# A change to a kernel

A Trainium2 kernel in raw Bass. Each change is traced through the code before it is run; then its result is given, and at the end why.

## The inputs

From the reference program:

~~~python
kernel_name = 'mk_xattn_ffn_d1_seqx_r8_5c5219'
~~~

The reference program's inputs, by name, type and shape:

~~~text
x: float32 [1, 1024, 128]
ctx_1024: float32 [1, 6404, 128]
mask_BxS2_bf1: bool [1, 6404]
L0_xattn_Wq: float32 [128, 1024]
L0_xattn_Wk: float32 [128, 256]
L0_xattn_Wv: float32 [128, 256]
L0_xattn_Wo: float32 [1024, 128]
L0_xattn_rel_pos_bias: float32 [16, 384]
L0_ffn_weight: float32 [128, 128]
L0_ffn_aux_weight1: float32 [128, 128]
L0_ffn_aux_weight2: float32 [128, 128]
L0_ffn_bias: float32 [128]
~~~

## The kernel

This version passes the check below. Parts that the changes do not touch are left out, as marked.

~~~python
from contextlib import ExitStack
import concourse.bass as bass
from concourse import mybir
ALU = mybir.AluOpType
ACT = mybir.ActivationFunctionType
AX = mybir.AxisListType
F32 = mybir.dt.float32
F32R = mybir.dt.float32r
BF16 = mybir.dt.bfloat16
F16 = mybir.dt.float16
I32 = mybir.dt.int32
U8 = mybir.dt.uint8
P = 128
ROWS = 1024
KEYS = 6404
DM = 128
HEADS = 16
GROUPS = 4
REP = HEADS // GROUPS
D = 64
CLIP = 383
ALL_TILES = -(-KEYS // 256) * 2
KEYS_PAD = ALL_TILES * P
PAD_TILES = ALL_TILES - KEYS // P
TILES = -(-KEYS // P)
KEY_ITEMS = ALL_TILES // 2
QUERY_ITEMS = ROWS // P * 2
RING = 4
SPARE_PARTS = 6
assert TILES * P % SPARE_PARTS == 0 and 2 * SPARE_PARTS <= QUERY_ITEMS
ITEM = 2 * P
CTX_PART = 512
CTX_PARTS = KEYS_PAD // CTX_PART
# ... lines 34 to 42 stand in the diff
UNIT = 512
HALVES = ROWS // UNIT
BLOCKS = UNIT // P
VCOLS = 2 * D + 1
ONES = 2 * D
AMP = 2 ** 4
SCALE = float(AMP * AMP)
ROOT_PEN = float(2 ** 15)
PEN = ROOT_PEN * ROOT_PEN
TOP_HI, TOP_LO = float(2 ** 15), float(2 ** 4)
ROW_NEGMAX_HI, ROW_PEN, ROW_NEGMAX_LO = 64, 65, 96
EPS = 1e-5
# ... lines 55 to 58 left out
LOADS = -(-KEYS // LOAD)
LOAD_TILES = LOAD // P
FIRST_PIECE = 3
# ... lines 62 to 67 left out
LEAST = -3.0e38
# ... lines 69 to 82 left out
    far = iter([t for t in [*range(last, TILES), *range(last)] if t not in BAND[u]])
# ... lines 84 to 94 left out
    far = [(r, c) for c in [*range(FIRST_PIECE, PIECES), *range(FIRST_PIECE)] for r in range(BLOCKS)
           if not near_piece(u, r, c)]
    odd = [(r, c) for r, c in far if (r ^ 1, c) not in far]
    far = [piece for piece in far if piece not in odd]
    far = far[:BLOCKS] + odd + far[BLOCKS:]
    near = [(r, c) for c in range(FIRST_PIECE) for r in range(BLOCKS) if near_piece(u, r, c)]
    order, at = [], {}
    for j in range(TILES):
        for _ in range(2 if j == DOUBLE_J else 1):
# ... lines 104 to 114 left out
    far, joins = FAR[u][BLOCKS:], []
# ... lines 116 to 119 left out
        far = far[n:]
# ... lines 121 to 127 left out
TABLE = max([t * P + u * UNIT + UNIT for u in range(HALVES) for t in BAND[u]]
            + [ORDER[u][i][1] * PIECE + ORDER[u][i][0] * P + u * UNIT + PIECE for u in range(HALVES) for i in NEAR[u]])
# ... lines 130 to 152 left out
def attention(nc, ins, out):
    outer = ExitStack()
    with outer:
        scr = {"k": nc.dram_tensor("k_scr", [2, GROUPS * D, KEYS_PAD], F16, kind="Internal").ap(),
               "q": nc.dram_tensor("q_scr", [2, HEADS * D, ROWS], F16, kind="Internal").ap(),
               "bias": nc.dram_tensor("bias_scr", [HEADS, TABLE + P], F32, kind="Internal").ap(),
# ... lines 159 to 168 stand in the diff
        kcols = TILES * P
        self.hilo = ctx.enter_context(nc.sbuf_tensor("k_hilo", [P, kcols], F16))
        self.high = ctx.enter_context(nc.sbuf_tensor("k_high", [P, kcols], F16))
        self.seek = ctx.enter_context(nc.sbuf_tensor("k_seek", [P, kcols], F16))
        self.s_seek = [ctx.enter_context(nc.semaphore(f"a_ks{c}")) for c in range(LOADS)]
        self.s_scores = [ctx.enter_context(nc.semaphore(f"a_k{c}")) for c in range(LOADS)]
    def cols(self, c):
        return slice(c * LOAD, min((c + 1) * LOAD, TILES * P))
    def load_seek(self, sp, scr, g, c):
        sp.dma_start(self.seek[0:D, self.cols(c)], scr["k"][0, bass.ds(g * D, D), self.cols(c)]
                     ).then_inc(self.s_seek[c], 16)
    def load_scores(self, sp, scr, g, c):
        for part, to in enumerate((self.hilo[0:D, self.cols(c)], self.hilo[D:P, self.cols(c)])):
            sp.dma_start(to, scr["k"][part, bass.ds(g * D, D), self.cols(c)]
# ... lines 183 to 188 stand in the diff
    if role == "act":
        act.wait_ge(s_dve, base_dve + 6)
        act.activation(sd, var, ACT.Sqrt).then_inc(s_act, 1)
        return
    dve.tensor_reduce(mean, x, AX.X, ALU.add).then_inc(s_dve, 1)
    dve.wait_ge(s_dve, base_dve + 1)
    dve.tensor_scalar(mean, mean, -1.0 / DM, None, ALU.mult).then_inc(s_dve, 1)
    dve.wait_ge(s_dve, base_dve + 2)
    dve.tensor_tensor(xc, x, mean.unsqueeze(2).to_broadcast(wide), ALU.add).then_inc(s_dve, 1)
    dve.wait_ge(s_dve, base_dve + 3)
    dve.tensor_tensor(sq, xc, xc, ALU.mult).then_inc(s_dve, 1)
    dve.wait_ge(s_dve, base_dve + 4)
    dve.tensor_reduce(var, sq, AX.X, ALU.add).then_inc(s_dve, 1)
    dve.wait_ge(s_dve, base_dve + 5)
    dve.tensor_scalar(var, var, 1.0 / DM, EPS, ALU.mult, ALU.add).then_inc(s_dve, 1)
    dve.wait_ge(s_act, base_act + 1)
    dve.reciprocal(rs, sd).then_inc(s_dve, 1)
    dve.wait_ge(s_dve, base_dve + 7)
# ... lines 207 to 213 stand in the diff
        def sem(name):
            return ctx.enter_context(nc.semaphore(name))
        x = sb("x", [P, ROWS // P, DM], F32)
        xc = sb("xc", [P, ROWS // P, DM], F32)
        sq = sb("sq", [P, ROWS // P, DM], F32)
# ... lines 219 to 233 stand in the diff
        most = sb("most", [DM, 4], F32)
        weighed = sb("weighed", [DM, 3], F32)
        bound = sb("bound", [P, 3], F32)
        power = sb("power", [P, 2], F32)
        ratio = sb("ratio", [P, 4], F32)
# ... lines 239 to 278 stand in the diff
        s_v = sem("p_v")
        s_vh = sem("p_vh")
# ... lines 281 to 291 stand in the diff
            if value > 0:
                eng.wait_ge(sem_, value)
        def fill_of(n):
# ... lines 295 to 317 stand in the diff
                    early(n)
                if late is not None and n - ahead >= KEY_ITEMS:
# ... lines 320 to 335 stand in the diff
                    sp.dma_start(dst(part), src[:, :, 0:width]).then_inc(s_out[f % SLOTS], 16)
            def store_values(i):
                sp.wait_ge(s_vl, 2 * i + 2)
                sp.wait_ge(s_ones, 2 if i == KEY_ITEMS // 2 - 1 else 1)
# ... lines 340 to 422 stand in the diff
                after(pe, s_vl, v - 1)
                for t in range(2):
# ... lines 425 to 494 stand in the diff
                dve.tensor_tensor(weighed[:, 0:1], most[:, 0:1], most[:, 3:4], ALU.mult).then_inc(s_bnd, 1)
                dve.tensor_tensor(weighed[:, 1:2], most[:, 1:2], most[:, 3:4], ALU.mult).then_inc(s_bnd, 1)
                dve.tensor_scalar(weighed[:, 2:3], most[:, 2:3], 1.0, None, ALU.mult).then_inc(s_bnd, 1)
# ... lines 498 to 503 left out
                dve.tensor_tensor(ratio[:, 1:2], ratio[:, 0:1], bound[:, 2:3], ALU.mult).then_inc(s_scale, 1)
                dve.wait_ge(s_scale, 3)
                dve.tensor_scalar(ratio[:, 2:3].bitcast(I32), ratio[:, 1:2].bitcast(I32), 1, 0x7F800000,
                                  ALU.logical_shift_right, ALU.bitwise_and).then_inc(s_scale, 1)
                dve.wait_ge(s_scale, 4)
# ... lines 509 to 555 stand in the diff
                    after(act, s_vout[v // 2 % SLOTS], v // 2 // SLOTS * 16)
                src = v_ps[:, v % 2, :].rearrange("p (t g n) -> p g t n", t=2, n=D)
                to = vst[:, v // 2 % SLOTS, :, v % 2 * 2:v % 2 * 2 + 2, :]
                act.activation(to[:, :, :, D:2 * D], src, ACT.Copy).then_inc(s_vh, 1)
            def spare_rows(n):
                part = n - KEY_ITEMS
                if part < 2 * SPARE_PARTS:
                    to, cols = (keys.seek, keys.high)[part // SPARE_PARTS], TILES * P // SPARE_PARTS
                    cols = slice(part % SPARE_PARTS * cols, (part % SPARE_PARTS + 1) * cols)
                    act.activation(to[D:P, cols], mask_row[D:P, cols], ACT.Identity, scale=row_const[D:P, 0:1],
                                   bias=row_const[D:P, 1:2])
            def relative_bias():
                act.wait_ge(s_bias, 16)
# ... lines 569 to 640 stand in the diff
        s_copy = sem("a_copy")
        s_best = sem("a_best")
# ... lines 643 to 649 left out
        s_lo = sem("a_lo")
# ... lines 651 to 655 left out
        def after(eng, sem_, value):
            if value > 0:
                eng.wait_ge(sem_, value)
# ... lines 659 to 680 left out
        def _(sp):
# ... lines 682 to 686 left out
            def load_keys(g, before):
                for c in KEYS_FIRST.values() if before is None else KEYS_ORDER:
# ... lines 689 to 703 stand in the diff
                sp.dma_start(q_low[0:D, u, :], query(h, 1, u)).then_inc(s_q[u], 16)
            def sliding(src, h):
                row = src[h:h + 1, 0:TABLE]
                return bass.AP(row.tensor, row.offset, [[1, P], [1, TABLE]])
            def load_table(h, b):
# ... lines 709 to 721 stand in the diff
                load_query(h, 0)
                if new_group is not None:
# ... lines 724 to 736 stand in the diff
                load_head(h, h // REP if h % REP == 0 else None)
# ... lines 738 to 754 left out
        def _(pe):
# ... lines 756 to 815 left out
            def slot(h, s, more):
                groups = h // REP + 1
                if s + LAG < STEPS or more:
                    scores(*ahead(h, s), groups if s + LAG < STEPS else (h + 1) // REP + 1)
# ... lines 820 to 826 stand in the diff
            through_heads(slot)
        @block.scalar
        def _(act):
# ... lines 830 to 863 left out
            def slot(h, s, more):
                if s in (TILES - 1, STEPS - 1):
                    take_sums(h, s // TILES)
                if s + LAG < STEPS or more:
# ... lines 868 to 874 stand in the diff
            through_heads(slot)
        @block.vector
        def _(dve):
# ... lines 878 to 964 left out
            def slot(h, s, more):
# ... lines 966 to 975 left out
                elif s + LAG == STEPS:
# ... lines 977 to 994 stand in the diff
                low_parts(0, s)
            through_heads(slot)
        @block.gpsimd
        def _(pool):
# ... lines 999 to 1028 left out
        def sb(name, shape, dt):
            return ctx.enter_context(nc.sbuf_tensor(name, shape, dt))
        def sem(name):
            return ctx.enter_context(nc.semaphore(name))
# ... lines 1033 to 1036 left out
        xc = sb("fxc", [P, NB, DM], F32)
        sq = sb("fsq", [P, NB, DM], F32)
        st = sb("fst", [P, 4, NB], F32)
        res = sb("res", [P, NB, DM], F32)
        ident = sb("fident", [P, P], F32)
        wo = sb("wo", [P, NE, DM], F32)
        w = sb("w", [DM, 3, DM], F32)
        bias = sb("bias", [DM, 1], F32)
# ... lines 1045 to 1059 left out
        s_ln = sem("f_ln")
        s_sqrt = sem("f_sqrt")
        s_x1 = sem("f_x1")
        s_res = sem("f_res")
        s_out = sem("f_out")
# ... lines 1065 to 1067 left out
        def normalise(eng, e, done):
            cols = attn[:, :, e * P:(e + 1) * P].rearrange("p r (h n) -> p r h n", h=2)
            eng.tensor_tensor(cols, cols, den[:, :, 2 * e:2 * e + 2].unsqueeze(3).to_broadcast([P, NB, 2, D]),
                              ALU.mult).then_inc(done, 1)
# ... lines 1072 to 1179 left out
    ins = dict(aps)
    attention(nc, ins, aps["out"])
def kernel(x, ctx_1024, mask_BxS2_bf1, L0_xattn_Wq, L0_xattn_Wk, L0_xattn_Wv, L0_xattn_Wo,
# ... lines 1183 to 1188 left out
    ctxT = np.zeros((DM, KEYS_PAD), f32)
# ... lines 1190 to 1192 left out
    mask_col = mask.reshape(-1, P).T
    expo = (np.arange(0, D, 2, dtype=f32) / f32(D)).astype(np.float64)
    inv = (f32(1) / (10000.0 ** expo).astype(f32)).astype(f32)
    inv = np.repeat(inv, 2)[None, :]
# ... lines 1197 to 1203 stand in the diff
    row_const[ROW_PEN, 0], row_const[ROW_PEN, 1] = ROOT_PEN, -ROOT_PEN
    row_const[[ROW_NEGMAX_HI, ROW_NEGMAX_LO], 1] = TOP_HI, TOP_LO
# ... lines 1206 to 1218 stand in the diff
    arrays = {"in_" + k: np.ascontiguousarray(v) for k, v in arrays.items()}
    nc = bacc.Bacc("TRN2", target_bir_lowering=False, num_devices=1)
    aps = {k[3:]: nc.dram_tensor(k, v.shape, mybir.dt.from_np(v.dtype), kind="ExternalInput").ap()
           for k, v in arrays.items()}
    aps["out"] = nc.dram_tensor("out", (P, ROWS // P, DM), F32, kind="ExternalOutput").ap()
# ... lines 1224 to 1226 left out
~~~

## The check

Each version is built for the chip and then run in the instruction-level simulator with its race detector on. The run must end, and the outputs must be finite and agree with the reference within bounds. A version can fail by a data race, a semaphore race, a deadlock, NaN or inf, wrong values, a read of memory that it has not written, or a refusal by the build. The simulator fills memory that was never written with NaN and refuses most reads of bytes that still belong to an earlier tile.

## Change 1, to the kernel above

~~~diff
--- before.py
+++ after.py
@@ -34,9 +34,10 @@
 FILL = 4
 SLOTS = 3
 KEY_FILLS = -(-KEY_ITEMS // FILL)
-TABLE_STARTS = (0, 12, 26, 40)
-TABLE_TILES = [slice(lo, hi) for lo, hi in zip(TABLE_STARTS, TABLE_STARTS[1:] + (ALL_TILES,))]
-MASK_BEFORE = {0: (0,), 2: (1,), 8: (2,), 15: (3,)}
+TERMS = 3
+TABLES = 4
+DVE_NORMALISES = {2: (0, 1), 11: (4, 5), 15: (6, 7)}
+POOL_NORMALISES = {4: 2, 6: 3, 18: 8}
 VALUES_AT = {}
 for _v in range(KEY_ITEMS):
     VALUES_AT.setdefault(1 + _v * (QUERY_ITEMS - 1) // KEY_ITEMS, []).append(_v)
@@ -159,10 +160,11 @@
                "v": nc.dram_tensor("v_scr", [GROUPS, P, ALL_TILES * VCOLS], F16, kind="Internal").ap()}
         v_scale = outer.enter_context(nc.sbuf_tensor("v_scale", [P, 1], F32))
         keys = Keys(nc, outer)
-        project(nc, ins, scr, v_scale, keys)
+        seeking = Seeking(nc, outer)
+        project(nc, ins, scr, v_scale, keys, seeking)
         attn = outer.enter_context(nc.sbuf_tensor("attn", [P, ROWS // P, HEADS * D], F32))
         den = outer.enter_context(nc.sbuf_tensor("den", [P, ROWS // P, HEADS], F32))
-        attend(nc, ins, scr, v_scale, keys, attn, den)
+        attend(nc, scr, v_scale, keys, seeking, attn, den)
         finish(nc, ins, attn, den, out)
 class Keys:
     def __init__(self, nc, ctx):
@@ -183,6 +185,17 @@
                          ).then_inc(self.s_scores[c], 16)
         sp.dma_start(self.high[0:D, self.cols(c)], scr["k"][0, bass.ds(g * D, D), self.cols(c)]
                      ).then_inc(self.s_scores[c], 16)
+class Seeking:
+    def __init__(self, nc, ctx):
+        self.q_seek = ctx.enter_context(nc.sbuf_tensor("q_seek", [P, HALVES, UNIT], F16))
+        self.negmax = ctx.enter_context(nc.sbuf_tensor("negmax", [P, BLOCKS, P], F16))
+        self.near_top = ctx.enter_context(nc.sbuf_tensor("near_top", [P, HALVES, BLOCKS, FIRST_PIECE + 1], F32))
+        self.ident_h = ctx.enter_context(nc.sbuf_tensor("ident_h", [P, P], F16))
+        self.keep = ctx.enter_context(nc.sbuf_tensor("keep", [P, TILES], F32))
+        self.s_qs = [ctx.enter_context(nc.semaphore(f"a_qs{u}")) for u in range(HALVES)]
+    def load(self, sp, scr, h, u):
+        sp.dma_start(self.q_seek[0:D, u, :], scr["q"][0, bass.ds(h * D, D), u * UNIT:(u + 1) * UNIT]
+                     ).then_inc(self.s_qs[u], 16)
 def layer_norm(dve, act, x, xc, sq, st, s_dve, s_act, base_dve, base_act, factor, role):
     mean, var, sd, rs = (st[:, i, :] for i in range(4))
     wide = x.shape
@@ -207,7 +220,7 @@
     dve.tensor_scalar(rs, rs, factor, None, ALU.mult).then_inc(s_dve, 1)
     dve.wait_ge(s_dve, base_dve + 8)
     dve.tensor_tensor(xc, xc, rs.unsqueeze(2).to_broadcast(wide), ALU.mult).then_inc(s_dve, 1)
-def project(nc, ins, scr, v_scale, keys):
+def project(nc, ins, scr, v_scale, keys, seeking):
     with ExitStack() as ctx:
         def sb(name, shape, dt):
             return ctx.enter_context(nc.sbuf_tensor(name, shape, dt))
@@ -219,15 +232,15 @@
         st = sb("st", [P, 4, ROWS // P], F32)
         xT = sb("xT", [DM, ROWS], F32)
         ident = sb("ident", [P, P], F32)
-        wk = sb("wk", [DM, GROUPS * D], F32)
+        wk = sb("wk", [DM, 2, GROUPS * D], F32)
         wv = sb("wv", [DM, GROUPS * D], F32)
-        wq = sb("wq", [DM, HEADS * D], F32)
-        cos_q = sb("cos_q", [P, ROWS // P, D], F32)
-        sin_q = sb("sin_q", [P, ROWS // P, D], F32)
-        cos_k = sb("cos_k", [P, ALL_TILES, D], F32)
-        sin_k = sb("sin_k", [P, ALL_TILES, D], F32)
-        mask_in = sb("mask_in", [P, ALL_TILES], U8)
-        maskf = sb("maskf", [P, ALL_TILES], F32)
+        wq = sb("wq", [DM, 2, HEADS * D], F32)
+        cos_q = sb("cos_q", [P, ROWS], F32)
+        sin_q = sb("sin_q", [P, ROWS], F32)
+        tab_k = sb("tab_k", [P, TABLES, 2, CTX_PART], F32)
+        mask_row = sb("mask_row", [P, KEYS_PAD], U8)
+        mask_b = sb("mask_b", [P, KEYS_PAD], BF16)
+        mask_col = sb("mask_col", [P, ALL_TILES], U8)
         valid = sb("valid", [P, PAD_TILES], F32)
         ctxT = sb("ctxT", [DM, KEYS_PAD], F32)
         largest = sb("largest", [DM, CTX_PARTS], F32)
@@ -239,40 +252,44 @@
         k_scale = sb("k_scale", [P, 1], F32)
         q_scale = sb("q_scale", [P, 1], F32)
         ones = sb("ones", [P, P], F32)
-        t_cos = sb("t_cos", [P, 2, 512], F32)
-        t_sin = sb("t_sin", [P, 2, 512], F32)
-        rot = sb("rot", [P, 2, 512], F32)
+        t_cos = sb("t_cos", [P, TERMS, 512], F32)
+        t_sin = sb("t_sin", [P, TERMS, 512], F32)
+        rot = sb("rot", [P, TERMS, 512], F32)
         parts = sb("parts", [P, SLOTS, 2, FILL * 512], F16)
         vst = sb("vst", [P, SLOTS, GROUPS, 4, VCOLS], F16)
-        prod = ctx.enter_context(nc.psum_tensor("prod", [P, 2, 512], F32))
-        turned = ctx.enter_context(nc.psum_tensor("turned", [P, 2, 512], F32))
-        mask_row = sb("mask_row", [P, TILES * P], U8)
-        row_const = sb("p_row_const", [P, 3], F32)
+        row_const = sb("row_const", [P, 3], F32)
+        bias = sb("p_bias", [HEADS, TABLE + P], F32)
+        far = sb("p_far", [HEADS, 1], F32)
+        straight = ctx.enter_context(nc.psum_tensor("straight", [P, 2, 512], F32))
+        swapped = ctx.enter_context(nc.psum_tensor("swapped", [P, 2, 512], F32))
         v_ps = ctx.enter_context(nc.psum_tensor("v_ps", [P, 2, 512], F32))
         x_ps = ctx.enter_context(nc.psum_tensor("x_ps", [P, 2, 4, P], F32))
         s_x = sem("p_x")
         s_mask = sem("p_mask")
+        s_maskb = sem("p_maskb")
         s_w = sem("p_w")
+        s_wsw = sem("p_wsw")
         s_spare = sem("p_spare")
-        s_tab = [sem(f"p_tab{i}") for i in range(len(TABLE_TILES))]
+        s_tab = [sem(f"p_tab{i}") for i in range(TABLES)]
         s_late = sem("p_late")
+        s_valid = sem("p_valid")
         s_ctx = [sem(f"p_ctx{i}") for i in range(CTX_PARTS)]
         s_ln = sem("p_ln")
         s_sqrt = sem("p_sqrt")
         s_xT = sem("p_xT")
         s_xTs = sem("p_xTs")
-        s_maskf = sem("p_maskf")
         s_masked = sem("p_masked")
         s_ones_f = sem("p_ones_f")
         s_big = sem("p_big")
         s_bnd = sem("p_bnd")
         s_scale = sem("p_scale")
+        s_wk = sem("p_wk")
+        s_wq = sem("p_wq")
         s_wv = sem("p_wv")
         s_bmm = sem("p_bmm")
         s_proj = sem("p_proj")
         s_terms = sem("p_terms")
         s_rot = sem("p_rot")
-        s_turn = sem("p_turn")
         s_hi = sem("p_hi")
         s_lo = sem("p_lo")
         s_out = [sem(f"p_out{i}") for i in range(SLOTS)]
@@ -281,11 +298,10 @@
         s_vl = sem("p_vl")
         s_ones = sem("p_ones")
         s_vout = [sem(f"p_vout{i}") for i in range(SLOTS)]
-        bias = sb("p_bias", [HEADS, TABLE + P], F32)
-        far = sb("p_far", [HEADS, 1], F32)
         s_bias = sem("p_bias_in")
         s_rel = sem("p_rel")
         s_bout = sem("p_bout")
+        s_set = sem("p_set")
         k_dst = scr["k"].rearrange("part (pair p) k -> part p pair k", p=P)
         q_dst = scr["q"].rearrange("part (pair p) k -> part p pair k", p=P)
         def after(eng, sem_, value):
@@ -295,23 +311,14 @@
             return n // FILL if n < KEY_ITEMS else KEY_FILLS + (n - KEY_ITEMS) // FILL
         def query_of(n):
             i = n - KEY_ITEMS
-            return i // FILL % 2 * FILL + i % FILL, i // (2 * FILL)
+            return i // (2 * FILL) * FILL + i % FILL, i // FILL % 2
         def stored(n):
-            f = fill_of(n)
-            slot = parts[:, f % SLOTS]
+            slot = parts[:, fill_of(n) % SLOTS]
             if n < KEY_ITEMS:
-                return slot.rearrange("p part (pair n) -> p part pair n", pair=2)[
-                    :, :, :, n % FILL * ITEM:(n % FILL + 1) * ITEM]
-            return slot.rearrange("p part (pair n) -> p part pair n", pair=4)[
-                :, :, :, (n - KEY_ITEMS) % FILL * P:((n - KEY_ITEMS) % FILL + 1) * P]
-        def turned_of(n):
-            return turned[:, n % 2, :].rearrange("p (pair n) -> p pair n", pair=2 if n < KEY_ITEMS else 4)
-        def key_items(early, ahead=0, late=None):
-            for n in range(KEY_ITEMS + ahead):
-                if n < KEY_ITEMS:
-                    early(n)
-                if late is not None and n >= ahead:
-                    late(n - ahead)
+                first = n % 2 * 1024 + n // 2 % 2 * CTX_PART
+            else:
+                first = (n - KEY_ITEMS) % FILL * UNIT
+            return slot[:, :, first:first + 512]
         def with_values(early, ahead, late, value):
             for n in range(KEY_ITEMS, KEY_ITEMS + QUERY_ITEMS + ahead):
                 if n < KEY_ITEMS + QUERY_ITEMS:
@@ -320,16 +327,17 @@
                     late(n - ahead)
                 for v in VALUES_AT.get(n - KEY_ITEMS, []):
                     value(v)
+        wide = [P, ROWS // P, DM]
         block = ctx.enter_context(nc.Block())
         @block.sync
         def _(sp):
             def load_context(c):
                 cols = slice(c * CTX_PART, (c + 1) * CTX_PART)
                 sp.dma_start(ctxT[:, cols], ins["ctxT"][:, cols]).then_inc(s_ctx[c], 16)
-            def load_tables(i):
-                tiles = TABLE_TILES[i]
-                sp.dma_start(cos_k[:, tiles, :], ins["cos_k"][:, tiles, :]).then_inc(s_tab[i], 16)
-                sp.dma_start(sin_k[:, tiles, :], ins["sin_k"][:, tiles, :]).then_inc(s_tab[i], 16)
+            def load_tables(c):
+                cols = slice(c * CTX_PART, (c + 1) * CTX_PART)
+                sp.dma_start(tab_k[:, c % TABLES, 0, :], ins["cos_k"][:, cols]).then_inc(s_tab[c % TABLES], 16)
+                sp.dma_start(tab_k[:, c % TABLES, 1, :], ins["sin_k"][:, cols]).then_inc(s_tab[c % TABLES], 16)
             def store(f, dst, width):
                 for part in range(2):
                     src = parts[:, f % SLOTS, part, :].rearrange("p (a n) -> p a n", a=dst(part).shape[1])
@@ -340,83 +348,74 @@
                 cols = slice(i * 4 * VCOLS, (i + 1) * 4 * VCOLS)
                 sp.dma_start(scr["v"].rearrange("g p n -> p g n")[:, :, cols],
                              vst[:, i % SLOTS].rearrange("p g t n -> p g (t n)")).then_inc(s_vout[i % SLOTS], 16)
+            def stored_fill(f):
+                sp.wait_ge(s_out[f % SLOTS], 32 * (f // SLOTS + 1))
             def queries(n):
                 i = n - KEY_ITEMS
                 if i < LOADS:
                     keys.load_seek(sp, scr, 0, LOAD_ORDER[i])
-                elif i < 2 * LOADS:
-                    keys.load_scores(sp, scr, 0, i - LOADS)
                 if i % FILL == FILL - 1:
                     sp.wait_ge(s_lo, n + 1)
-                    r, half = query_of(n)
-                    u = r // FILL
-                    store(fill_of(n), lambda part: q_dst[part, :, half * 4:(half + 1) * 4, u * UNIT:(u + 1) * UNIT], UNIT)
+                    pair, u = query_of(n)
+                    first = pair // FILL * FILL
+                    store(fill_of(n), lambda part: q_dst[part, :, first:first + FILL, u * UNIT:(u + 1) * UNIT], UNIT)
+                if i % FILL == 1 and i // FILL in (1, 2):
+                    u = i // FILL - 1
+                    stored_fill(KEY_FILLS + u)
+                    seeking.load(sp, scr, 0, u)
             def values(v):
                 if v % 2 == 1:
                     store_values(v // 2)
+            sp.dma_start(mask_row[:, :], ins["mask_row"].to_broadcast([P, KEYS_PAD])).then_inc(s_mask, 16)
+            sp.dma_start(wk[:, :, :], ins["wk"]).then_inc(s_w, 16)
+            sp.dma_start(wv[:, :], ins["wv"]).then_inc(s_w, 16)
+            for c in range(CTX_PARTS):
+                load_context(c)
+                if c == 6:
+                    sp.dma_start(wq[:, 0, :], ins["wq"][:, 0, :]).then_inc(s_w, 16)
+            for c in range(TABLES):
+                load_tables(c)
             sp.dma_start(x[:, :, :], ins["x"]).then_inc(s_x, 16)
             sp.dma_start(ident[:, :], ins["ident"]).then_inc(s_x, 16)
-            sp.dma_start(wk[:, :], ins["wk"]).then_inc(s_w, 16)
-            sp.dma_start(wv[:, :], ins["wv"]).then_inc(s_w, 16)
-            sp.dma_start(wq[:, :], ins["wq"]).then_inc(s_w, 16)
-            sp.dma_start(mask_in[:, :], ins["mask_col"]).then_inc(s_mask, 16)
-            for c in range(4):
-                load_context(c)
-            load_tables(0)
-            for c in range(4, CTX_PARTS):
-                load_context(c)
-            for i in range(1, len(TABLE_TILES)):
-                load_tables(i)
+            sp.dma_start(wq[:, 1, :], ins["wq"][:, 1, :]).then_inc(s_wsw, 16)
             sp.dma_start(bias[:, :], ins["bias_ext"]).then_inc(s_bias, 16)
             sp.dma_start(row_const[:, :], ins["row_const"]).then_inc(s_spare, 16)
-            sp.dma_start(mask_row[D:P, :], ins["mask_row"][:, 0:TILES * P].to_broadcast([D, TILES * P])
-                         ).then_inc(s_spare, 16)
-            sp.dma_start(cos_q[:, :, :], ins["cos_q"]).then_inc(s_late, 16)
-            sp.dma_start(sin_q[:, :, :], ins["sin_q"]).then_inc(s_late, 16)
-            sp.dma_start(valid[:, :], ins["valid"]).then_inc(s_late, 16)
+            sp.dma_start(mask_col[:, :], ins["mask_col"]).then_inc(s_spare, 16)
+            sp.dma_start(cos_q[:, :], ins["cos_q"]).then_inc(s_late, 16)
+            sp.dma_start(sin_q[:, :], ins["sin_q"]).then_inc(s_late, 16)
+            sp.dma_start(valid[:, :], ins["valid"]).then_inc(s_valid, 16)
             for f in range(KEY_FILLS):
+                for c in range(2 * f, min(2 * f + 2, CTX_PARTS)):
+                    if c + TABLES < CTX_PARTS:
+                        sp.wait_ge(s_terms, 2 * c + 2)
+                        load_tables(c + TABLES)
                 first, last = f * FILL, min((f + 1) * FILL, KEY_ITEMS)
                 sp.wait_ge(s_lo, last)
                 store(f, lambda part: k_dst[part, :, :, first * ITEM:last * ITEM], (last - first) * ITEM)
-            for slot in range(SLOTS):
-                sp.wait_ge(s_out[slot], 32 * len(range(slot, KEY_FILLS, SLOTS)))
+            for f in range(KEY_FILLS - SLOTS, KEY_FILLS):
+                stored_fill(f)
             sp.wait_ge(s_rel, 2)
             sp.dma_start(scr["bias"], bias[:, :]).then_inc(s_bout, 16)
             with_values(queries, 0, None, values)
             sp.wait_ge(s_bout, 16)
+            for f in range(fill_of(KEY_ITEMS + QUERY_ITEMS - 1) - SLOTS + 1, fill_of(KEY_ITEMS + QUERY_ITEMS - 1) + 1):
+                stored_fill(f)
             for slot in range(SLOTS):
-                sp.wait_ge(s_out[slot], 32 * len(range(slot, fill_of(KEY_ITEMS + QUERY_ITEMS - 1) + 1, SLOTS)))
                 sp.wait_ge(s_vout[slot], 16 * len(range(slot, KEY_ITEMS // 2, SLOTS)))
         @block.tensor
         def _(pe):
+            def both(n, w, cols, moving):
+                after(pe, s_terms, n - 1)
+                pe.matmul(straight[:, n % 2, :], w[:, 0, cols], moving, start=True, stop=True)
+                pe.matmul(swapped[:, n % 2, :], w[:, 1, cols], moving, start=True, stop=True).then_inc(s_proj, 1)
             def project_keys(n):
-                pe.wait_ge(s_ctx[n * ITEM // CTX_PART], 16)
-                after(pe, s_terms, n - 1)
-                for t in range(2):
-                    mm = pe.matmul(prod[:, n % 2, t * 256:(t + 1) * 256], ctxT[:, n * ITEM + t * P:n * ITEM + (t + 1) * P],
-                                   wk[:, :], start=True, stop=True)
-                mm.then_inc(s_proj, 1)
-            def transpose_keys(n):
-                pe.wait_ge(s_rot, n + 1)
-                after(pe, s_lo, n - 1)
-                for pair in range(2):
-                    for t in range(2):
-                        mm = pe.transpose(turned[:, n % 2, (pair * 2 + t) * P:(pair * 2 + t + 1) * P],
-                                          rot[:, n % 2, t * 256 + pair * P:t * 256 + (pair + 1) * P],
-                                          ident[:, :])
-                mm.then_inc(s_turn, 1)
+                c, pair = n // 2, n % 2
+                if pair == 0:
+                    pe.wait_ge(s_masked, c + 1)
+                both(n, wk, slice(pair * P, (pair + 1) * P), ctxT[:, c * CTX_PART:(c + 1) * CTX_PART])
             def project_queries(n):
-                r, half = query_of(n)
-                pe.wait_ge(s_terms, n - 1)
-                pe.matmul(prod[:, n % 2, :], xT[:, r * P:(r + 1) * P], wq[:, half * 512:(half + 1) * 512],
-                          start=True, stop=True).then_inc(s_proj, 1)
-            def transpose_queries(n):
-                pe.wait_ge(s_rot, n + 1)
-                pe.wait_ge(s_lo, n - 1)
-                for pair in range(4):
-                    cols = slice(pair * P, (pair + 1) * P)
-                    mm = pe.transpose(turned[:, n % 2, cols], rot[:, n % 2, cols], ident[:, :])
-                mm.then_inc(s_turn, 1)
+                pair, u = query_of(n)
+                both(n, wq, slice(pair * P, (pair + 1) * P), xT[:, u * UNIT:(u + 1) * UNIT])
             def project_values(v):
                 if v == 0:
                     pe.wait_ge(s_wv, 1)
@@ -425,70 +424,54 @@
                     mm = pe.matmul(v_ps[:, v % 2, t * 256:(t + 1) * 256], ctxT[:, v * ITEM + t * P:v * ITEM + (t + 1) * P],
                                    wv[:, :], start=True, stop=True)
                 mm.then_inc(s_v, 1)
-            pe.wait_ge(s_w, 48)
-            pe.wait_ge(s_x, 32)
-            project_keys(0)
-            project_keys(1)
             pe.wait_ge(s_ones_f, 1)
             pe.wait_ge(s_bnd, 7)
             pe.matmul(x_ps[:, 0, 0, 0:3], ones[:, :], weighed[:, :], start=True, stop=True).then_inc(s_bmm, 1)
-            transpose_keys(0)
-            for n in range(2, KEY_ITEMS + 1):
-                if n < KEY_ITEMS:
-                    project_keys(n)
-                transpose_keys(n - 1)
+            pe.wait_ge(s_wk, 1)
+            for n in range(KEY_ITEMS):
+                project_keys(n)
+            pe.wait_ge(s_x, 32)
             pe.wait_ge(s_ln, 9)
             pe.wait_ge(s_scale, 1)
             for r in range(ROWS // P):
                 pe.transpose(x_ps[:, r // 4, r % 4, :], xc[:, r, :], ident[:, :]).then_inc(s_xT, 1)
+            pe.wait_ge(s_wq, 1)
             pe.wait_ge(s_xTs, 2)
-            with_values(project_queries, 1, transpose_queries, project_values)
+            with_values(project_queries, 0, None, project_values)
         @block.vector
         def _(dve):
-            def terms(n, shape, cos, sin):
+            def terms(n, cos, sin):
                 dve.wait_ge(s_proj, n + 1)
-                after(dve, s_rot, n - 1)
-                def view(t):
-                    if len(shape) == 3:
-                        return t.rearrange("p (h n) -> p h n", n=D)
-                    return t.rearrange("p (t g n) -> p t g n", g=GROUPS, n=D)
-                src, to = view(prod[:, n % 2, :]), view(t_sin[:, n % 2, :])
-                dve.tensor_tensor(view(t_cos[:, n % 2, :]), src, cos.to_broadcast(shape), ALU.mult)
-                half = shape[:-1] + [D // 2]
-                lead = (slice(None),) * (len(shape) - 1)
-                for a, b in ((0, 1), (1, 0)):
-                    at = lead + (slice(a * D // 2, (a + 1) * D // 2),)
-                    other = lead + (slice(b * D // 2, (b + 1) * D // 2),)
-                    mm = dve.tensor_tensor(to[at], src[other], sin[at].to_broadcast(half), ALU.mult)
-                mm.then_inc(s_terms, 1)
+                after(dve, s_rot, n - TERMS + 1)
+                dve.tensor_tensor(t_cos[:, n % TERMS, :], straight[:, n % 2, :], cos, ALU.mult)
+                dve.tensor_tensor(t_sin[:, n % TERMS, :], swapped[:, n % 2, :], sin, ALU.mult).then_inc(s_terms, 1)
             def key_terms(n):
-                if n * 2 in TABLE_STARTS:
-                    dve.wait_ge(s_masked, 2 * TABLE_STARTS.index(n * 2) + 2)
-                tiles = slice(n * 2, n * 2 + 2)
-                terms(n, [P, 2, GROUPS, D], cos_k[:, tiles, :].unsqueeze(2), sin_k[:, tiles, :].unsqueeze(2))
+                c = n // 2
+                if n % 2 == 0:
+                    dve.wait_ge(s_tab[c % TABLES], 32 * (c // TABLES + 1))
+                terms(n, tab_k[:, c % TABLES, 0, :], tab_k[:, c % TABLES, 1, :])
             def query_terms(n):
-                r, half = query_of(n)
-                terms(n, [P, HEADS // 2, D], cos_q[:, r:r + 1, :], sin_q[:, r:r + 1, :])
+                _, u = query_of(n)
+                cols = slice(u * UNIT, (u + 1) * UNIT)
+                terms(n, cos_q[:, cols], sin_q[:, cols])
             def low(n):
                 dve.wait_ge(s_hi, n + 1)
                 to = stored(n)
-                scale = k_scale if n < KEY_ITEMS else q_scale
-                dve.scalar_tensor_tensor(out=to[:, 1], in0=turned_of(n), scalar=scale[:, :], in1=to[:, 0],
-                                         op0=ALU.mult, op1=ALU.subtract).then_inc(s_lo, 1)
+                dve.tensor_tensor(to[:, 1], rot[:, n % TERMS, :], to[:, 0], ALU.subtract).then_inc(s_lo, 1)
             def value_low(v):
                 dve.wait_ge(s_vh, v + 1)
                 src = v_ps[:, v % 2, :].rearrange("p (t g n) -> p g t n", t=2, n=D)
                 to = vst[:, v // 2 % SLOTS, :, v % 2 * 2:v % 2 * 2 + 2, :]
                 dve.tensor_tensor(to[:, :, :, 0:D], src, to[:, :, :, D:2 * D], ALU.subtract).then_inc(s_vl, 1)
             def scales():
+                dve.wait_ge(s_w, 48)
+                for i, w in enumerate((wk[:, 0, :], wv[:, :], wq[:, 0, :])):
+                    dve.tensor_reduce(most[:, i:i + 1], w, AX.X, ALU.max, apply_absolute_value=True
+                                      ).then_inc(s_bnd, 1)
                 for c in range(CTX_PARTS):
-                    dve.wait_ge(s_ctx[c], 16)
+                    dve.wait_ge(s_masked, c + 1)
                     dve.tensor_reduce(largest[:, c:c + 1], ctxT[:, c * CTX_PART:(c + 1) * CTX_PART], AX.X, ALU.max,
                                       apply_absolute_value=True).then_inc(s_big, 1)
-                dve.wait_ge(s_w, 48)
-                for i, w in enumerate((wk, wv, wq)):
-                    dve.tensor_reduce(most[:, i:i + 1], w[:, :], AX.X, ALU.max, apply_absolute_value=True
-                                      ).then_inc(s_bnd, 1)
                 dve.wait_ge(s_big, CTX_PARTS)
                 dve.tensor_reduce(most[:, 3:4], largest[:, :], AX.X, ALU.max).then_inc(s_bnd, 1)
                 dve.wait_ge(s_bnd, 4)
@@ -509,47 +492,62 @@
                 dve.tensor_scalar(k_scale[:, :], ratio[:, 2:3], 2.0 ** 64, float(AMP), ALU.mult, ALU.mult
                                   ).then_inc(s_scale, 1)
                 dve.wait_ge(s_scale, 5)
+                dve.tensor_scalar(wk[:, :, :], wk[:, :, :], k_scale[:, :], None, ALU.mult).then_inc(s_wk, 1)
                 dve.reciprocal(ratio[:, 3:4], k_scale[:, :]).then_inc(s_scale, 1)
                 dve.wait_ge(s_scale, 6)
                 dve.tensor_scalar(q_scale[:, :], ratio[:, 3:4], SCALE, None, ALU.mult).then_inc(s_scale, 1)
                 dve.tensor_scalar(power[:, 0:1].bitcast(I32), bound[:, 1:2].bitcast(I32), 0x7F800000, None,
                                   ALU.bitwise_and).then_inc(s_scale, 1)
+            def normalise(step):
+                mean, var, sd, rs = (st[:, i, :] for i in range(4))
+                dve.wait_ge(*((s_x, 32) if step == 0 else (s_sqrt, 1) if step == 6 else (s_ln, step)))
+                if step == 0:
+                    mm = dve.tensor_reduce(mean, x[:, :, :], AX.X, ALU.add)
+                elif step == 1:
+                    mm = dve.tensor_scalar(mean, mean, -1.0 / DM, None, ALU.mult)
+                elif step == 4:
+                    mm = dve.tensor_reduce(var, sq[:, :, :], AX.X, ALU.add)
+                elif step == 5:
+                    mm = dve.tensor_scalar(var, var, 1.0 / DM, EPS, ALU.mult, ALU.add)
+                elif step == 6:
+                    mm = dve.reciprocal(rs, sd)
+                else:
+                    mm = dve.tensor_scalar(rs, rs, float(D) ** -0.5, None, ALU.mult)
+                mm.then_inc(s_ln, 1)
+            def late_scales():
                 dve.wait_ge(s_scale, 8)
                 dve.tensor_scalar(power[:, 1:2], power[:, 0:1], 2.0 ** -14, None, ALU.mult).then_inc(s_scale, 1)
                 dve.wait_ge(s_scale, 9)
                 dve.reciprocal(v_scale[:, :], power[:, 1:2]).then_inc(s_scale, 1)
                 dve.wait_ge(s_scale, 10)
                 dve.tensor_scalar(wv[:, :], wv[:, :], v_scale[:, :], None, ALU.mult).then_inc(s_wv, 1)
+                dve.wait_ge(s_wsw, 16)
+                dve.tensor_scalar(wq[:, :, :], wq[:, :, :], q_scale[:, :], None, ALU.mult).then_inc(s_wq, 1)
             dve.memset(ones[:, :], 1.0).then_inc(s_ones_f, 1)
-            dve.wait_ge(s_mask, 16)
-            dve.tensor_copy(maskf[:, :], mask_in[:, :]).then_inc(s_maskf, 1)
-            dve.wait_ge(s_x, 32)
-            layer_norm(dve, None, x[:, :, :], xc[:, :, :], sq[:, :, :], st, s_ln, s_sqrt, 0, 0,
-                       float(D) ** -0.5, "dve")
-            key_terms(0)
-            key_terms(1)
             scales()
-            for n in range(2, KEY_ITEMS + 2):
+            for n in range(KEY_ITEMS + 2):
                 if n < KEY_ITEMS:
                     key_terms(n)
-                low(n - 2)
+                if n >= 2:
+                    low(n - 2)
+                if n == 4:
+                    late_scales()
+                for step in DVE_NORMALISES.get(n, ()):
+                    normalise(step)
             for half in range(2):
                 dve.wait_ge(s_xT, 4 * (half + 1))
                 dve.tensor_copy(xT[:, half * 512:(half + 1) * 512].rearrange("p (r n) -> p r n", r=4),
                                 x_ps[:, half]).then_inc(s_xTs, 1)
-            dve.wait_ge(s_late, 48)
+            dve.wait_ge(s_late, 32)
             with_values(query_terms, 2, low, value_low)
         @block.scalar
         def _(act):
             def high(n):
-                act.wait_ge(s_turn, n + 1)
-                if n == 0:
-                    act.wait_ge(s_scale, 7)
+                act.wait_ge(s_rot, n + 1)
                 f = fill_of(n)
                 if n % FILL == 0 or n >= KEY_ITEMS and (n - KEY_ITEMS) % FILL == 0:
                     after(act, s_out[f % SLOTS], f // SLOTS * 32)
-                scale = k_scale if n < KEY_ITEMS else q_scale
-                act.activation(stored(n)[:, 0], turned_of(n), ACT.Copy, scale=scale[:, :]).then_inc(s_hi, 1)
+                act.activation(stored(n)[:, 0], rot[:, n % TERMS, :], ACT.Copy).then_inc(s_hi, 1)
             def value_high(v):
                 act.wait_ge(s_v, v + 1)
                 if v % 2 == 0:
@@ -569,72 +567,88 @@
                 act.activation(far[:, :], bias[:, 0:1], ACT.Copy, scale=-SCALE).then_inc(s_rel, 1)
                 act.wait_ge(s_rel, 1)
                 act.activation(bias[:, :], bias[:, :], ACT.Identity, scale=SCALE, bias=far[:, :]).then_inc(s_rel, 1)
-            layer_norm(None, act, x[:, :, :], xc[:, :, :], sq[:, :, :], st, s_ln, s_sqrt, 0, 0, 1.0, "act")
+            def seeking_constants():
+                act.wait_ge(s_spare, 32)
+                act.activation(seeking.q_seek[D:P, :, :], mask_row[D:P, 0:ROWS].rearrange("p (u n) -> p u n", u=HALVES),
+                               ACT.Identity, scale=0.0, bias=row_const[D:P, 2:3])
+                act.activation(seeking.keep[:, :], mask_col[:, 0:TILES], ACT.Copy)
+                act.wait_ge(s_x, 32)
+                act.activation(seeking.ident_h[:, :], ident[:, :], ACT.Copy)
+            act.wait_ge(s_mask, 16)
+            for c in range(CTX_PARTS):
+                cols = slice(c * CTX_PART, (c + 1) * CTX_PART)
+                act.activation(mask_b[:, cols], mask_row[:, cols], ACT.Copy).then_inc(s_maskb, 1)
             for n in range(KEY_ITEMS):
+                if n == 2:
+                    seeking_constants()
+                if n == KEY_ITEMS // 2 + 4:
+                    layer_norm(None, act, x[:, :, :], xc[:, :, :], sq[:, :, :], st, s_ln, s_sqrt, 0, 0, 1.0, "act")
                 if n == KEY_ITEMS - 3:
                     relative_bias()
                 high(n)
-            act.wait_ge(s_spare, 32)
             with_values(spare_rows, 2, high, value_high)
         @block.gpsimd
         def _(pool):
-            def mask_tables(i):
-                tiles = TABLE_TILES[i]
-                pool.wait_ge(s_tab[i], 32)
-                for tab in (cos_k, sin_k):
-                    pool.tensor_tensor(tab[:, tiles, :], tab[:, tiles, :], maskf[:, tiles].unsqueeze(2).to_broadcast(
-                        [P, tiles.stop - tiles.start, D]), ALU.mult).then_inc(s_masked, 1)
+            mean, rs = st[:, 0, :], st[:, 3, :]
+            def normalise(step):
+                pool.wait_ge(s_ln, step)
+                if step == 2:
+                    mm = pool.tensor_tensor(xc[:, :, :], x[:, :, :], mean.unsqueeze(2).to_broadcast(wide), ALU.add)
+                elif step == 3:
+                    mm = pool.tensor_tensor(sq[:, :, :], xc[:, :, :], xc[:, :, :], ALU.mult)
+                else:
+                    mm = pool.tensor_tensor(xc[:, :, :], xc[:, :, :], rs.unsqueeze(2).to_broadcast(wide), ALU.mult)
+                mm.then_inc(s_ln, 1)
             def rotate(n):
                 pool.wait_ge(s_terms, n + 1)
-                after(pool, s_turn, n - 1)
-                pool.tensor_tensor(rot[:, n % 2, :], t_cos[:, n % 2, :], t_sin[:, n % 2, :], ALU.add
+                after(pool, s_lo, n - TERMS + 1)
+                pool.tensor_tensor(rot[:, n % TERMS, :], t_cos[:, n % TERMS, :], t_sin[:, n % TERMS, :], ALU.add
                                    ).then_inc(s_rot, 1)
             pool.memset(vst[:, :, :, :, ONES], 1.0).then_inc(s_ones, 1)
-            pool.wait_ge(s_maskf, 1)
+            pool.memset(seeking.negmax[:, :, :], 0.0).then_inc(s_set, 1)
+            pool.memset(seeking.near_top[:, :, :, :], LEAST).then_inc(s_set, 1)
+            pool.wait_ge(s_set, 2)
+            pool.memset(seeking.negmax[:, :, ROW_PEN], ROOT_PEN).then_inc(s_set, 1)
+            for c in range(CTX_PARTS):
+                pool.wait_ge(s_ctx[c], 16)
+                pool.wait_ge(s_maskb, c + 1)
+                cols = slice(c * CTX_PART, (c + 1) * CTX_PART)
+                pool.tensor_tensor(ctxT[:, cols], ctxT[:, cols], mask_b[:, cols], ALU.mult).then_inc(s_masked, 1)
             for n in range(KEY_ITEMS + QUERY_ITEMS):
-                for i in MASK_BEFORE.get(n, ()):
-                    mask_tables(i)
                 rotate(n)
-            pool.wait_ge(s_late, 48)
+                if n in POOL_NORMALISES:
+                    normalise(POOL_NORMALISES[n])
+            pool.wait_ge(s_valid, 16)
             last = KEY_ITEMS // 2 - 1
             pool.wait_ge(s_vout[last % SLOTS], 16 * (last // SLOTS))
             for g in range(GROUPS):
                 mm = pool.tensor_copy(vst[:, last % SLOTS, g, 4 - PAD_TILES:4, ONES], valid[:, :])
             mm.then_inc(s_ones, 1)
-def attend(nc, ins, scr, v_scale, keys, attn, den):
+def attend(nc, scr, v_scale, keys, seeking, attn, den):
     with ExitStack() as ctx:
         def sb(name, shape, dt):
             return ctx.enter_context(nc.sbuf_tensor(name, shape, dt))
         def sem(name):
             return ctx.enter_context(nc.semaphore(name))
         k_hilo, k_high, k_seek = keys.hilo, keys.high, keys.seek
+        q_seek, negmax, near_top = seeking.q_seek, seeking.negmax, seeking.near_top
+        ident_h, keep, s_qs = seeking.ident_h, seeking.keep, seeking.s_qs
         s_ks, s_k = keys.s_seek, keys.s_scores
         values = sb("values", [P, TILES, VCOLS], F16)
         table = sb("table", [P, 2, TABLE], F32)
         q_hihi = sb("q_hihi", [P, HALVES, UNIT], F16)
         q_low = sb("q_low", [P, HALVES, UNIT], F16)
-        q_seek = sb("q_seek", [P, HALVES, UNIT], F16)
         prob = sb("prob", [P, P_BUFS, UNIT], F32)
         prob_lo = sb("prob_lo", [P, P_BUFS, UNIT], BF16)
         seen = sb("seen", [P, SEEN_BUFS, 2, PIECE], BF16)
         near_sum = sb("near_sum", [P, 2, PIECE], BF16)
-        near_top = sb("near_top", [P, HALVES, BLOCKS, FIRST_PIECE + 1], F32)
         best = sb("best", [P, HALVES, BLOCKS, PIECE], BF16)
         top = sb("top", [P, 2, BLOCKS], F32)
-        negmax = sb("negmax", [P, BLOCKS, P], F16)
-        ident = sb("aident", [P, P], F32)
-        ident_h = sb("ident_h", [P, P], F16)
-        row_const = sb("row_const", [P, 3], F32)
-        mask_col = sb("mask_col", [P, ALL_TILES], U8)
-        keep = sb("keep", [P, TILES], F32)
         o_sb = sb("o_sb", [P, HALVES, BLOCKS, VCOLS], F32)
         s_ps = ctx.enter_context(nc.psum_tensor("s_ps", [P, S_BUFS, 512], F32))
         a_ps = ctx.enter_context(nc.psum_tensor("a_ps", [P, A_BUFS, 512], F32))
         o_ps = ctx.enter_context(nc.psum_tensor("o_ps", [P, 2, 512], F32))
-        s_c = sem("a_c")
-        s_set = sem("a_set")
         s_val = [sem(f"a_val{c}") for c in range(LOADS)]
-        s_qs = [sem("a_qs0"), sem("a_qs1")]
         s_q = [sem("a_q0"), sem("a_q1")]
         s_tab = sem("a_tab")
         s_seek = sem("a_seek")
@@ -689,15 +703,14 @@
                     lo, hi = c * LOAD_TILES, min((c + 1) * LOAD_TILES, TILES)
                     if before is not None:
                         sp.wait_ge(s_sc, before + KEYS_USED[c])
-                        keys.load_scores(sp, scr, g, c)
+                    keys.load_scores(sp, scr, g, c)
+                    if before is not None:
                         sp.wait_ge(s_pv, before + KEYS_USED[c])
                     sp.dma_start(values[:, lo:hi, :],
                                  scr["v"][g, :, lo * VCOLS:hi * VCOLS].rearrange("p (t n) -> p t n", n=VCOLS)
                                  ).then_inc(s_val[c], 16)
             def query(h, part, u):
                 return scr["q"][part, bass.ds(h * D, D), u * UNIT:(u + 1) * UNIT]
-            def load_seek(h, u):
-                sp.dma_start(q_seek[0:D, u, :], query(h, 0, u)).then_inc(s_qs[u], 16)
             def load_query(h, u):
                 sp.dma_start(q_hihi[0:D, u, :], query(h, 0, u)).then_inc(s_q[u], 16)
                 sp.dma_start(q_hihi[D:P, u, :], query(h, 0, u)).then_inc(s_q[u], 16)
@@ -709,13 +722,13 @@
                 sp.dma_start(table[:, b, :], sliding(scr["bias"], h)).then_inc(s_tab, 16)
             def load_head(h, new_group):
                 sp.wait_ge(s_seek, (h * 2 - 1) * SEEKS)
-                load_seek(h, 0)
+                seeking.load(sp, scr, h, 0)
                 sp.wait_ge(s_pv, (h - 1) * STEPS + 1)
                 load_table(h, h % 2)
                 if new_group is not None:
                     load_seek_keys(new_group, RELOAD_ORDER[:-1], (h * 2 - 1) * SEEKS)
                 sp.wait_ge(s_seek, h * 2 * SEEKS)
-                load_seek(h, 1)
+                seeking.load(sp, scr, h, 1)
                 if new_group is not None:
                     load_seek_keys(new_group, RELOAD_ORDER[-1:])
                 sp.wait_ge(s_sc, h * STEPS - TILES)
@@ -724,13 +737,8 @@
                     load_keys(new_group, h * STEPS - TILES)
                 sp.wait_ge(s_sc, h * STEPS)
                 load_query(h, 1)
-            sp.dma_start(row_const[:, :], ins["row_const"]).then_inc(s_c, 16)
-            load_seek(0, 0)
-            sp.dma_start(ident[:, :], ins["ident"]).then_inc(s_c, 16)
-            sp.dma_start(mask_col[:, :], ins["mask_col"]).then_inc(s_c, 16)
             load_table(0, 0)
             load_query(0, 0)
-            load_seek(0, 1)
             load_keys(0, None)
             load_query(0, 1)
             for h in range(1, HEADS):
@@ -820,7 +828,6 @@
                 for h2, u, j in searched(h, s, more):
                     seek(h2, u, j, h2 // REP + 1, more or j < ROW_STEP)
                 products(h, s, groups)
-            pe.wait_ge(s_set, 7)
             first_search(lambda h, u, j: seek(h, u, j, 1))
             for s in range(LAG):
                 scores(0, s, 1)
@@ -868,7 +875,6 @@
                     exponentials(*ahead(h, s))
                 for search in searched(h, s, more):
                     seek(*search)
-            act.wait_ge(s_set, 7)
             first_search(seek)
             for s in range(LAG):
                 exponentials(0, s)
@@ -977,18 +983,6 @@
                     low_parts(h, STEPS)
                 for search in searched(h, s, more):
                     seek_far(*search)
-            dve.memset(prob[:, 0:HALVES, :], 0.0).then_inc(s_set, 1)
-            dve.memset(near_top[:, :, :, :], LEAST).then_inc(s_set, 1)
-            dve.wait_ge(s_c, 16 * 3)
-            dve.tensor_copy(ident_h[:, :], ident[:, :]).then_inc(s_set, 1)
-            dve.tensor_copy(keep[:, :], mask_col[:, 0:TILES]).then_inc(s_set, 1)
-            dve.wait_ge(s_set, 4)
-            dve.tensor_scalar(q_seek[D:P, :, :], prob[D:P, 0:HALVES, :], row_const[D:P, 2:3], None, ALU.add
-                              ).then_inc(s_set, 1)
-            dve.tensor_copy(negmax[:, :, :], prob[:, 0, :].rearrange("p (r n) -> p r n", n=P)).then_inc(s_set, 1)
-            dve.wait_ge(s_set, 6)
-            dve.tensor_scalar(negmax[:, :, ROW_PEN], prob[:, 0, 0:BLOCKS], ROOT_PEN, None, ALU.add).then_inc(s_set, 1)
-            dve.wait_ge(s_set, 7)
             first_search(seek)
             for s in range(LAG):
                 near_bias(0, s)
@@ -1197,7 +1191,12 @@
     sign = np.where(np.arange(D) < D // 2, -1.0, 1.0).astype(f32)
     def rotary(fn, positions):
         angle = (inv * positions.astype(f32)[:, None]).astype(np.float64)
-        return fn(angle).astype(f32).reshape(-1, P, D).transpose(1, 0, 2)
+        return fn(angle).astype(f32)
+    def two_heads(table):
+        return np.concatenate([table, table], axis=1).T
+    def and_swapped(weight):
+        w = np.asarray(weight)
+        return np.stack([w, np.roll(w.reshape(DM, -1, 2, D // 2), 1, axis=2).reshape(w.shape)], axis=1)
     ext = np.abs(np.arange(TABLE + P) - (ROWS - 1)).clip(0, CLIP)
     bias_ext = np.asarray(L0_xattn_rel_pos_bias)[:, ext]
     row_const = np.zeros((P, 3), f32)
@@ -1206,13 +1205,15 @@
     row_const[ROW_PEN, 2] = ROOT_PEN
     arrays = {
         "x": xr, "ctxT": ctxT, "mask_row": mask[None, :], "mask_col": mask_col,
-        "wq": np.asarray(L0_xattn_Wq), "wk": np.asarray(L0_xattn_Wk), "wv": np.asarray(L0_xattn_Wv),
+        "wq": and_swapped(L0_xattn_Wq), "wk": and_swapped(L0_xattn_Wk), "wv": np.asarray(L0_xattn_Wv),
         "wo": np.asarray(L0_xattn_Wo).reshape(-1, P, DM).transpose(1, 0, 2),
         "w": np.stack([np.asarray(a) for a in (L0_ffn_weight, L0_ffn_aux_weight1, L0_ffn_aux_weight2)], axis=1),
         "bias": np.asarray(L0_ffn_bias)[:, None],
         "bias_ext": bias_ext,
-        "cos_k": rotary(np.cos, np.arange(KEYS_PAD)), "sin_k": sign * rotary(np.sin, np.arange(KEYS_PAD)),
-        "cos_q": rotary(np.cos, np.arange(ROWS)[::-1]), "sin_q": sign * rotary(np.sin, np.arange(ROWS)[::-1]),
+        "cos_k": two_heads(rotary(np.cos, np.arange(KEYS_PAD))),
+        "sin_k": two_heads(sign * rotary(np.sin, np.arange(KEYS_PAD))),
+        "cos_q": two_heads(rotary(np.cos, np.arange(ROWS)[::-1])),
+        "sin_q": two_heads(sign * rotary(np.sin, np.arange(ROWS)[::-1])),
         "valid": (np.arange(KEYS_PAD).reshape(-1, P).T[:, -PAD_TILES:] < KEYS).astype(f32),
         "ident": np.eye(P, dtype=f32), "row_const": row_const,
     }
~~~

### Trace

1. Hunks in order.
- Constants: mask tables go; TERMS=3, TABLES=4, DVE_NORMALISES and POOL_NORMALISES arrive.
- `Seeking` owns q_seek, negmax, near_top, ident_h, keep and s_qs across both phases.
- `project` allocations: doubled wk/wq, tab_k ring, mask_row, mask_b, mask_col, three-deep t_cos/t_sin/rot; PSUM straight and swapped replace prod and turned.
- Semaphores: s_maskb, s_wsw, s_valid, s_wk, s_wq, s_set added; s_maskf, s_turn removed.
- `query_of`, `stored`, sync loads, table ring, stores and early q_seek loads change.
- PE: projection comes out transposed, with no transposes of keys. DVE: terms, low, scales, spread layer norm. ACT: mask copies, high from rot, constants, Sqrt at a chosen item. Pool: ctxT masking, three norm steps, rotate.
- `attend`: constants and s_c/s_set removed, score keys loaded there.
- Host: stacked swapped weights, transposed rotary tables.

2. Numbers. ALL_TILES = 26*2 = 52, KEYS_PAD = 6656, TILES = 51, KEY_ITEMS = 26, QUERY_ITEMS = 16, CTX_PARTS = 13, KEY_FILLS = 7.

3. Do the new layouts agree with the stores? Key item n uses chunk n//2 and pair n%2, at `n % 2 * 1024 + n // 2 % 2 * CTX_PART`. Items 0..3 land at 0, 1024, 512, 1536, that is two pairs of 1024 columns. Items 24, 25 land at 0 and 1024, and the store width is 512. For queries, i=0..3 are pairs 0..3 of u=0, i=4..7 the same pairs of u=1, i=8..11 pairs 4..7 of u=0. `first = pair // FILL * FILL` gives the same block of pairs. The layouts match.

4. PSUM: straight, swapped, v_ps and x_ps take two banks each, eight in all. Each matmul has a 128-column stationary operand and writes 512 fp32, one bank. PE item 2 waits s_terms >= 1, so bank 0 of both tensors has been read by `terms(0)`. The operands are legal, and Pool touches SBUF only.

5. Table ring: DVE waits `32 * (c // TABLES + 1)`. Sync reloads slot c%4 after s_terms >= 2c+2, meaning both pairs of chunk c are finished. For c=0 that is 2, for c=8 it is 18, loading chunk 12. Chunk 4 is needed at item 8 and is issued in fill 0, whose last wait is s_lo >= 4, met in DVE trip 5. No cycle there.

6. Three-deep ring: `terms(3)` waits s_rot >= 1; `rotate(3)` waits s_lo >= 1, and low(0) follows high(0) through s_hi. Slot 0 is therefore free at both writes.

7. Masks and scales: Pool masks chunk c after s_ctx[c] and s_maskb >= c+1; DVE reads it after s_masked >= c+1. s_bnd receives three weight maxima, then the fourth after s_big >= 13, then three products, and PE waits 7. wk is scaled after s_scale >= 5 and PE waits s_wk. Zeroed masked context also zeroes V, but those keys carry the penalty row built from row_const, so the values are not visibly changed.

8. Layer norm is now split over three engines, so each handoff needs tracing. DVE trip 2 does steps 0, 1 (s_ln = 2). Pool does step 2 after rotate(4) and step 3 after rotate(6) (s_ln = 4). Could DVE trip 11, `wait_ge(s_ln, 4)`, block Pool? Pool needs terms through item 6 only, and trip 11 has passed terms 11. It proceeds; steps 4 and 5 bring s_ln to 6.

9. Step 6 waits `(s_sqrt, 1)` in DVE trip 15, from `15: (6, 7)`. Who increments s_sqrt? Only ACT, in `layer_norm(..., "act")`, under `if n == KEY_ITEMS // 2 + 4`, which is 13+4 = 17. The call precedes `high(17)`, yet `high(0)` to `high(16)` stand before it in ACT's program.

10. What does `high(16)` need? It waits `s_rot >= 17`. That increment comes from Pool's `rotate(16)`, which waits `s_terms >= 17`, the increment of `terms(16)`. DVE issues `key_terms(16)` at the top of trip 16. But trip 15 runs key_terms(15), low(13), then normalise(6), which waits for s_sqrt.

11. The values at the stop: DVE has s_terms = 16 and s_lo = 14 and waits s_sqrt >= 1. Pool has completed rotate(15), s_rot = 16, and waits s_terms >= 17. ACT has completed high(15), s_hi = 16, and waits s_rot >= 17, two items short of the Sqrt. Does any other engine increment one of these? In its key items PE only adds s_proj, which is not the missing value; sync can add none of the three. s_ln >= 6 is already met, so the Sqrt operands are ready, but ACT's queue is in order and cannot skip high(16). The cycle DVE → ACT → Pool → DVE is closed by unconditional waits, on every schedule.

12. Could the cycle be avoided by a different constant? KEY_ITEMS follows from KEYS = 6404 and gives 26, so the ACT point is 17. ACT needs terms through 16 and DVE has issued terms through 15. It misses by one item.

13. Remaining places. SBUF: the project buffers plus keys and seeking add to about 197,000 bytes before p_bias; TABLE's defining lines are partly left out, so the total cannot be formed. The old key tables (26,624 bytes) and maskf went away in exchange. Seeking loads at i=5 and 9 wait fills 7 and 8, stored at i=3 and 7. s_late 32 and s_valid 16 match their DMAs. q_seek rows 64..127, keep and ident_h are written by ACT after s_spare 32, s_mask and s_x; negmax's penalty column waits s_set 2. Nothing there comes ahead of the stop.

14. Weighing. The certain fault is the wait cycle at DVE trip 15, before any query item. No data race or unwritten read was found in the part that runs before it, and a build refusal has no support beyond an unformed space total. The forecast is a hang: DVE waiting on s_sqrt, ACT on s_rot, Pool on s_terms.

Verdict before the run: it deadlocks (chance of passing: 3 in 100).

### Result

The version deadlocked.

~~~text
DeadlockException: Deadlock detected!
simulate(): machine quiescent with 23 timeline(s) still parked — deadlock:
  Core 0: DVE waits for ACT, ACT waits for PL, PL waits for DVE.
  Core 0: DVE is stuck at I-610 (Reciprocal, kernel.py:513): p_sqrt (Sem142) is 0 and must be >= 1. ACT I-893 (Activation, kernel.py:204) would add 1, but comes 3 instructions after I-890, where ACT is stuck.
  Core 0: ACT is stuck at I-890 (EventSemaphore, just before kernel.py:550): p_rot (Sem156) is 16 and must be >= 17. PL I-1129 (TensorTensor, kernel.py:605) would add 1, but comes 1 instruction after I-1128, where PL is stuck; 25 more instructions would add to it.
  Core 0: PL is stuck at I-1128 (EventSemaphore, just before kernel.py:605): p_terms (Sem155) is 16 and must be >= 17. DVE I-617 (TensorTensor, kernel.py:447) would add 1, but comes 4 instructions after I-610, where DVE is stuck; 25 more instructions would add to it.
  C
~~~

## Trying a fix

Steps 9 to 11 found this: DVE at p_sqrt 0, ACT at p_rot 16 of 17, PL at p_terms 16 of 17. Reciprocal must follow `key_terms(16)`; trip 17 does so with one trip spare and leaves ACT's Sqrt point alone. The message is cut after those three.

~~~diff
--- before.py
+++ after.py
@@ -37,5 +37,5 @@
 TERMS = 3
 TABLES = 4
-DVE_NORMALISES = {2: (0, 1), 11: (4, 5), 15: (6, 7)}
+DVE_NORMALISES = {2: (0, 1), 11: (4, 5), 17: (6, 7)}
 POOL_NORMALISES = {4: 2, 6: 3, 18: 8}
 VALUES_AT = {}
~~~

By trip 17 DVE has issued `terms(16)`, so Pool can rotate item 16, ACT can finish `high(16)` and the Sqrt runs. Pool's step 8 follows `rotate(18)`, which needs trip 18, so `s_ln` gets its eighth count without a cycle. No count or space changes. The risk lies in what the hang hid: the query items, the early `q_seek` loads and the attention phase. Their printed waits and layouts recount cleanly, but left-out lines remain unseen. Chance of passing: 85 in 100.

The patched version passed the check.

The run confirms that `17: (6, 7)` ends the hang and that nothing behind it fails the check; the patched version was not run on a chip. It cures the fault: the Reciprocal now comes after `terms(16)`, which ACT's Sqrt needs first. It gives up only the early place of DVE's steps 6 and 7, by two trips. The eighth count of `s_ln` comes from DVE's step 7 in trip 17, not from Pool's step 8: that step waits for the eighth count and adds the ninth, for which PE waits. By the code, the Sqrt ahead of `high(16)` would serve too.

## Why change 1 failed

The deciding rule comes from the code and the message: each engine meets its waits in program order, so a Sqrt whose operands are ready still waits behind `high(16)`. In the kernel before the change, ACT called `layer_norm` ahead of its whole item loop and DVE ran its side before any item. The Trainium skill's PSUM page calls the ScalarE, VectorE and GpSimdE queues strict FIFO, so a chip would hang too (not run).

The trace in hindsight. The trace's forecast was right, and steps 9 to 11 decided it; their semaphore values match the message. Step 11 is false where it says ACT is "two items short of the Sqrt": only `high(16)` stands between, and the message puts the Sqrt 3 instructions after the stuck wait; step 12's "one item" is right. Step 4's "Each matmul ... writes 512 fp32" holds only for straight and swapped: each matmul into v_ps writes 256 columns, and the one for the bounds into x_ps writes 3; all stay within one bank. Step 13's "about 197,000 bytes" recounts to about 198,400 for the printed buffers. Its "Nothing there comes ahead of the stop" is false as to time: ACT runs `seeking_constants` before `high(2)` and Pool fills negmax before its item loop, though neither is at fault. The space total rested on TABLE, whose inputs are left out; the patched version, with the same allocations, settles that it fits. That pass also settles the layout, ring, mask and early q_seek doubts as far as the check goes.

To carry over. When a step of one engine's work is interleaved into item loops on several engines, compare the item before which the producer signals with the item at which the consumer waits. The producer must not first need an item that the consumer issues only after that wait.
